# Pacing of the Pool engine's per-tile indirect gathers: pause points and their semaphore thresholds

A Trainium2 kernel in raw Bass, reviewed for correctness before it was run.

## The reference

~~~python
import numpy as np
import jax
import jax.numpy as jnp
def _softmax(x, axis=-1):
    return jax.nn.softmax(x, axis=axis)
def _gelu(x):
    return jax.nn.gelu(x, approximate=True)
def _silu(x):
    return jax.nn.silu(x)
def _sigmoid(x):
    return jax.nn.sigmoid(x)
def _layernorm(x, axis=-1, eps=1e-05):
    m = jnp.mean(x, axis=axis, keepdims=True)
    v = jnp.var(x, axis=axis, keepdims=True)
    return (x - m) / jnp.sqrt(v + eps)
def _scatter_add(tgt, idx, src, axis=0):
    return tgt.at[idx].add(src)
def _segment_sum(src, seg, n):
    return jax.ops.segment_sum(src, seg, n)
kernel_name = 'mk_gnn_preln_d1_gnn_r8_5e6148'
def setup_inputs(seed: int=0):
    np.random.seed(seed)
    _w = jnp.asarray
    def _rec_inputs():
        import jax
        import jax.numpy as jnp
        _gk = jax.random.key(seed)
        x = -0.0005121 + 1.001 * jax.random.normal(jax.random.fold_in(_gk, 1), (12500, 32), jnp.float32)
        src = jax.random.randint(jax.random.fold_in(_gk, 2), (400000,), 0, 12500, jnp.int32)
        dst = jax.random.randint(jax.random.fold_in(_gk, 3), (400000,), 0, 12500, jnp.int32)
        _o = jnp.argsort(dst, stable=True)
        src = src[_o]
        dst = dst[_o]
        edge_attr_16 = 0.00012405 + 0.99998 * jax.random.normal(jax.random.fold_in(_gk, 11), (400000, 16), jnp.float32)
        edge_type_8 = jax.random.randint(jax.random.fold_in(_gk, 13), (400000,), 0, 8, jnp.int32)
        node_type_4 = jax.random.randint(jax.random.fold_in(_gk, 14), (12500,), 0, 4, jnp.int32)
        return (x, src, dst, edge_attr_16, edge_type_8, node_type_4)
    x, src, dst, edge_attr_16, edge_type_8, node_type_4 = _rec_inputs()
    def _L0_gnn_setup():
        import jax, jax.numpy as jnp
        import numpy as np
        N = 12500
        E = 200000
        IN = 32
        OUT = 32
        NT = 4
        ET = 8
        ETE = 16
        ED = 16
        EAE = 16
        SLOPE = 0.2
        def _lrelu(v):
            return jnp.where(v >= 0, v, SLOPE * v)
        key = jax.random.key(seed)
        ks = jax.random.split(key, 10)
        x = jax.random.normal(ks[0], (N, IN), jnp.float32)
        edge_index = jax.random.randint(ks[1], (2, E), 0, N)
        node_type = jax.random.randint(ks[2], (N,), 0, NT)
        edge_type = jax.random.randint(ks[3], (E,), 0, ET)
        edge_attr = jax.random.normal(ks[4], (E, ED), jnp.float32)
        s = 1.0 / np.sqrt(IN)
        hetero_w = jax.random.uniform(ks[5], (NT, IN, OUT), jnp.float32, -s, s)
        hetero_b = jnp.zeros((NT, OUT), jnp.float32)
        edge_type_emb = jax.random.normal(ks[6], (ET, ETE), jnp.float32)
        edge_attr_w = jax.random.normal(ks[7], (ED, EAE), jnp.float32) / np.sqrt(ED)
        att_w = jax.random.normal(ks[8], (2 * OUT + ETE + EAE, 1), jnp.float32) * 0.1
        lin_w = jax.random.normal(ks[9], (OUT + EAE, OUT), jnp.float32) / np.sqrt(OUT + EAE)
        return dict(x=x, edge_attr=edge_attr, hetero_w=hetero_w, hetero_b=hetero_b, edge_type_emb=edge_type_emb, edge_attr_w=edge_attr_w, att_w=att_w, lin_w=lin_w, edge_index=edge_index, node_type=node_type, edge_type=edge_type)
    _L0_gnn_all = _L0_gnn_setup()
    _L0_gnn_in = {k: v for k, v in _L0_gnn_all.items() if k in ('hetero_w', 'hetero_b', 'edge_type_emb', 'edge_attr_w', 'att_w', 'lin_w')}
    del _L0_gnn_all
    return {'x': x, 'src': src, 'dst': dst, 'edge_attr_16': edge_attr_16, 'edge_type_8': edge_type_8, 'node_type_4': node_type_4, 'L0_gnn_hetero_w': _L0_gnn_in['hetero_w'], 'L0_gnn_hetero_b': _L0_gnn_in['hetero_b'], 'L0_gnn_edge_type_emb': _L0_gnn_in['edge_type_emb'], 'L0_gnn_edge_attr_w': _L0_gnn_in['edge_attr_w'], 'L0_gnn_att_w': _L0_gnn_in['att_w'], 'L0_gnn_lin_w': _L0_gnn_in['lin_w']}
def reference(x, src, dst, edge_attr_16, edge_type_8, node_type_4, L0_gnn_hetero_w, L0_gnn_hetero_b, L0_gnn_edge_type_emb, L0_gnn_edge_attr_w, L0_gnn_att_w, L0_gnn_lin_w):
    import jax
    import jax.numpy as jnp
    def _L0_gnn_ref(x, edge_attr, hetero_w, hetero_b, edge_type_emb, edge_attr_w, att_w, lin_w, edge_index, node_type, edge_type):
        import jax, jax.numpy as jnp
        import numpy as np
        N = 12500
        E = 200000
        IN = 32
        OUT = 32
        NT = 4
        ET = 8
        ETE = 16
        ED = 16
        EAE = 16
        SLOPE = 0.2
        def _lrelu(v):
            return jnp.where(v >= 0, v, SLOPE * v)
        xl = jnp.einsum('ni,nio->no', x, hetero_w[node_type]) + hetero_b[node_type]
        src, dst = (edge_index[0], edge_index[1])
        ete = _lrelu(edge_type_emb[edge_type])
        eae = _lrelu(edge_attr @ edge_attr_w)
        x_i = xl[dst]
        x_j = xl[src]
        alpha = _lrelu(jnp.concatenate([x_i, x_j, ete, eae], axis=-1) @ att_w)
        amax = jax.ops.segment_max(alpha, dst, num_segments=N)
        alpha = jnp.exp(alpha - amax[dst])
        denom = jax.ops.segment_sum(alpha, dst, num_segments=N)
        alpha = alpha / (denom[dst] + 1e-16)
        msg = jnp.concatenate([x_j, eae], axis=-1) @ lin_w * alpha
        out = jax.ops.segment_sum(msg, dst, num_segments=N)
        return out
    edge_index = jnp.stack([src, dst])
    h = jnp.maximum(_layernorm(x, axis=-1), 0.0)
    x = x + _L0_gnn_ref(h, edge_attr_16, L0_gnn_hetero_w, L0_gnn_hetero_b, L0_gnn_edge_type_emb, L0_gnn_edge_attr_w, L0_gnn_att_w, L0_gnn_lin_w, edge_index, node_type_4, edge_type_8)
    return x
_drawn_inputs = setup_inputs
def setup_inputs(seed=0):
    import zlib
    import numpy as np
    out = dict(_drawn_inputs(seed))
    spreads = {'L0_gnn_hetero_b': (0.0, 0.1)}
    factors = {'L0_gnn_edge_type_emb': 4.747}
    for name, (base, spread) in spreads.items():
        noise = np.random.default_rng([zlib.crc32(name.encode()), seed]).standard_normal(out[name].shape)
        drawn = base * np.exp(spread * noise) if base else spread * noise
        out[name] = jnp.asarray(drawn.astype(out[name].dtype))
    for name, factor in factors.items():
        out[name] = (out[name] * factor).astype(out[name].dtype)
    return out
~~~

## The kernel before

This version passed the check below.

Parts that the change does not touch are left out, as marked.

~~~python
import concourse.bass as bass
from concourse import mybir
from contextlib import ExitStack
N_NODES = 12500
N_EDGES = 400000
F_IN = 32
F_EDGE = 16
N_NODE_TYPES = 4
N_EDGE_TYPES = 8
SLOPE = 0.2
P = 128
EPP = N_EDGES // P
NPP = -(-N_NODES // P)
N_PAD = P * NPP
T = 25
CHUNKS = EPP // T
U = 5
ITERS = CHUNKS // U
TURNS = (11,)
BLOCK = 5
BPC = T // BLOCK
N_BLOCKS = N_EDGES // BLOCK
NO_ROWS = 10
DIGITS = (98, 4, 4, 8, 8)
DIGIT_AT = (0, 98, 102, 106, 114)
KD = sum(DIGITS)
LO = 128
PICK_T = 4
PICKS = -(-T // PICK_T)
TS = (4, 3, 4, 3, 4)
TS_BEFORE = (0, 4, 7, 11, 14)
TS_ITER = sum(TS)
TSM = max(TS)
SEL = CHUNKS * TSM
G = 5
TG = T // G
YW = F_IN + 2
NG = 7
GN = NPP // NG
VW = F_IN + 1
RW = F_IN + 3
META = 2 * T + 1
BIG = 3.0e38
OUT_OF = -float(2 ** 126)
ROUND = 12582912.0
N7 = 7
NODE_ITERS = NPP // N7
WARM_UP = 14
MB = N7 * N_NODE_TYPES
def gnn_kernel(nc, x, meta, dst_rows, dst_tmajor, type_tmajor, sel_src, row_edges, row_last, edge_attr_t, node_type,
               hetero_wT, hetero_bT, edge_type_emb, edge_attr_w, att_w, lin_w, out):
    fp32, bf16, i32 = mybir.dt.float32, mybir.dt.bfloat16, mybir.dt.int32
    ALU, ACT, AX = mybir.AluOpType, mybir.ActivationFunctionType, mybir.AxisListType
    ds = bass.ds
    table_dram = nc.dram_tensor("table_dram", (N_PAD, YW), fp32, kind="Internal").ap()
    digit_dram = nc.dram_tensor("digit_dram", (len(DIGITS), CHUNKS, T * P), bf16, kind="Internal").ap()
    score_dram = nc.dram_tensor("score_dram", (N_PAD,), fp32, kind="Internal").ap()
    sel_code_dram = nc.dram_tensor("sel_code_dram", (CHUNKS, TSM * P), mybir.dt.float16, kind="Internal").ap()
    rows_dram = nc.dram_tensor("rows_dram", (N_EDGES + N_PAD * BLOCK, RW), fp32, kind="Internal").ap()
    rows_pm = rows_dram[0:N_EDGES, :].rearrange("(p e) f -> p e f", p=P)
    rows_after = rows_dram[1:N_EDGES + 1, :].rearrange("(p e) f -> p e f", p=P)
    node_rows = rows_dram[N_EDGES:N_EDGES + N_PAD * BLOCK, :].rearrange("(p n) f -> p n f", p=P)
    row_blocks = rows_dram.rearrange("(b j) f -> b (j f)", j=BLOCK)
    ctx = ExitStack()
    with ctx:
        def sb(name, shape, dt=fp32):
            return ctx.enter_context(nc.sbuf_tensor(name, shape, dt))
        def sem(name):
            return ctx.enter_context(nc.semaphore(name))
        ident = sb("ident", [P, P])
        part = sb("part", [P, 1])
        free98 = sb("free98", [P, NPP])
        free128 = sb("free128", [P, P])
        half128 = sb("half128", [P, P])
        node_id = sb("node_id", [P, NPP])
        part_group = sb("part_group", [P, NG])
        group_row = sb("group_row", [MB, N7])
        group_sel = sb("group_sel", [MB, N7])
        types8 = sb("types8", [P, N_EDGE_TYPES])
        scores_w = sb("scores_w", [F_IN, YW])
        het_wT = sb("het_wT", [F_IN, P])
        het_bT = sb("het_bT", [F_IN, N_NODE_TYPES])
        node_w = sb("node_w", [P, YW])
        het_bT7 = sb("het_bT7", [F_IN, N7, N_NODE_TYPES])
        node_b = sb("node_b", [MB, YW])
        node_b7 = sb("node_b7", [MB, N7, YW])
        attr_w = sb("attr_w", [G * F_EDGE, G * F_EDGE])
        msg_w = sb("msg_w", [G * F_EDGE, G * VW])
        emb = sb("emb", [P, N_EDGE_TYPES, F_EDGE])
        emb_act = sb("emb_act", [P, N_EDGE_TYPES, F_EDGE])
        att_type = sb("att_type", [P, F_EDGE])
        type_score = sb("type_score", [P, N_EDGE_TYPES])
        parts = sb("parts", [P, 3, NG, VW * GN], bf16)
        x_sb = parts[:].rearrange("p k g m -> p (k g m)").bitcast(fp32)[:, 0:NPP * F_IN].rearrange(
            "p (n f) -> p n f", f=F_IN)
        h = sb("h", [P, NPP, F_IN])
        node_buf = sb("node_buf", [P, NPP * RW])
        table = node_buf[:, 0:NPP * YW].rearrange("p (n f) -> p n f", f=YW)
        def in_node_buf(at, shape, parts=P):
            size = shape[0] * shape[1]
            return node_buf[0:parts, at:at + size].rearrange("p (a b) -> p a b", b=shape[1])
        stat = sb("stat", [P, 4, NPP])
        ntype = sb("ntype", [P, NPP], i32)
        ntype_f = sb("ntype_f", [P, NPP])
        tmask = sb("tmask", [P, NPP, N_NODE_TYPES])
        hm = [sb(f"hm{k}", [P, N7, P]) for k in range(2)]
        hmask = [sb(f"hmask{k}", [P, MB]) for k in range(2)]
        hmT = [sb(f"hmT{k}", [P, N7 * P]) for k in range(2)]
        maskT = [sb(f"maskT{k}", [MB, P]) for k in range(2)]
        s_node = sb("s_node", [P, NPP])
        s_full = sb("s_full", [P, LO])
        s_rest = sb("s_rest", [P, LO])
        s_dst = sb("s_dst", [P, 3, LO], bf16)
        lo_digit = [sb(f"lo_digit{k}", [P, LO]) for k in range(3)]
        out_of = sb("out_of", [P, LO])
        row_base = sb("row_base", [P, 6])
        row_code = sb("row_code", [P, 1])
        digit_pen = sb("digit_pen", [P, 3])
        type_col = sb("type_col", [P, 1])
        type_row = sb("type_row", [P, N_EDGE_TYPES])
        dst_f = sb("dst_f", [P, EPP])
        hi_f = sb("hi_f", [P, EPP])
        dst_i = hi_f[:].bitcast(i32)
        meta_sb = [sb(f"meta{u}", [P, META], i32) for u in range(U)]
        attr_sb = [sb(f"attr{u}", [G * F_EDGE, TG * P]) for u in range(U)]
        hib_sb = [sb(f"hib{u}", [P, T * P], bf16) for u in range(U)]
        gath = [sb(f"gath{u}", [P, T, YW]) for u in range(U)]
        rows = [sb(f"rows{u}", [P, T, RW]) for u in range(U)]
        onehot = sb("onehot", [P, T * P], bf16)
        digit_i = node_buf[:, 0:EPP].bitcast(i32)
        digit_b = [onehot[:, 0:EPP], *(b[:, 0:EPP] for b in hib_sb[1:])]
        type_i = h[:].rearrange("p n f -> p (n f)")[:, 0:EPP].bitcast(i32)
        eae_s = in_node_buf(0, [2, TG * P // 2], G * F_EDGE)
        eae = in_node_buf(TG * P, [2, TG * P // 2], G * F_EDGE)
        dstc = [sb(f"dstc{u}", [P, T + 1]) for u in range(U)]
        hic = [sb(f"hic{u}", [P, BPC]) for u in range(U)]
        loc = [sb(f"loc{u}", [P, BPC]) for u in range(U)]
        sign_hi = hi_f[:, 0:BPC * P // 2].bitcast(bf16).rearrange("p (t m) -> p t m", m=P)
        sign_lo = hi_f[:, BPC * P // 2:BPC * (P + NPP) // 2].bitcast(bf16).rearrange("p (t m) -> p t m", m=NPP)
        pen = sb("pen", [P, T])
        dscore = sb("dscore", [P, T])
        msg = in_node_buf(2 * TG * P, [T, VW])
        alpha = sb("alpha", [P, T])
        mrun = sb("mrun", [P, T + 1])
        args = sb("args", [P, 2, T])
        wts = sb("wts", [P, 2, T])
        terms = in_node_buf(2 * TG * P + T * VW, [VW, T + 1])
        keep = sb("keep", [P, VW, T + 1])
        sums = sb("sums", [P, VW, T + 1])
        sel_code = sb("sel_code", [P, SEL], mybir.dt.float16)
        sel_node = sb("sel_node", [P, SEL])
        code_sb = [dst_f[:, (NG + u) * (TSM * P // 2):(NG + u + 1) * (TSM * P // 2)].bitcast(mybir.dt.float16)
                   for u in range(U)]
        sel_onehot = dst_f[:, 0:NG * TSM * P // 2].bitcast(bf16).rearrange("p (g e) -> p g e", g=NG)
        sel_mask = sb("sel_mask", [P, TSM, GN])
        sel_prod = h[:].rearrange("p n f -> p (n f)")[:, T * NPP:T * NPP + VW * GN].rearrange("p (f n) -> p f n", n=GN)
        table_group = [table[:, g * GN:(g + 1) * GN, 0:VW].rearrange("p n f -> p f n") for g in range(NG)]
        part_rest = [b[:].rearrange("p a b -> p (a b)")[:, 0:VW * GN].rearrange("p (f n) -> p f n", n=GN)
                     for b in (*rows, *hm)]
        def part_of(k, g):
            return parts[:, k, g, :].rearrange("p (f n) -> p f n", n=GN)
        last_in_buf = [(buf.rearrange("p (n j f) -> p n j f", j=BLOCK, f=RW), n) for buf, n in (
            *((b[:].bitcast(fp32)[:, 0:9 * BLOCK * RW], 9) for b in hib_sb),
            (dst_f[:, 0:17 * BLOCK * RW], 17), (hi_f[:, 0:17 * BLOCK * RW], 17),
            (node_buf[:, 0:19 * BLOCK * RW], 19))][::-1]
        last_at = [sum(n for _, n in last_in_buf[0:k]) for k in range(len(last_in_buf) + 1)]
        is_node = hm[0][:].rearrange("p a b -> p (a b)")[:, 0:NPP * (BLOCK + 1)].rearrange("p (n j) -> p n j", j=BLOCK + 1)
        is_last = hm[1][:].rearrange("p a b -> p (a b)")[:, 0:NPP * BLOCK].rearrange("p (n j) -> p n j", j=BLOCK)
        no_rows = gath[0][:].rearrange("p a b -> p (a b)")[:, 0:NO_ROWS * RW].rearrange("p (n f) -> p n f", f=RW)
        sel_tmp = [h[:].rearrange("p n f -> p (n f)")[:, k * 2 * SEL:(k + 1) * 2 * SEL] for k in range(3)]
        differ = sb("differ", [P, P], bf16)
        sign_sums = sb("sign_sums", [P, NPP])
        sign_parts = sb("sign_parts", [P, 3, NPP], bf16)
        cnt = sb("cnt", [P, NPP])
        pos = sb("pos", [P, NPP], i32)
        redge_i = sb("redge_i", [P, 4], i32)
        redge = sb("redge", [P, 4])
        rlast_i = sb("rlast_i", [P, P], i32)
        rlast = sb("rlast", [P, P])
        head = sb("head", [P, 8])
        head_idx = sb("head_idx", [P, 2], i32)
        own = sb("own", [P, RW])
        tails = sb("tails", [P, RW])
        contrib = sb("contrib", [P, P])
# ... lines 185 to 198 left out
        def bank(name, n=1):
            return ctx.enter_context(nc.psum_tensor(name, [P, n, 512], fp32))
# ... lines 201 to 255 left out
        hib_in = [sem(f"hib_in{u}") for u in range(U)]
        gathered = [sem(f"gathered{u}") for u in range(U)]
        stored = [sem(f"stored{u}") for u in range(U)]
        attr_mm = sem("attr_mm")
# ... lines 260 to 265 left out
        picked = sem("picked")
        args_ready = sem("args_ready")
        exp_done = sem("exp_done")
        keep_ready = sem("keep_ready")
        sums_ready = sem("sums_ready")
        rows_sums = sem("rows_sums")
        head_idx_ready = sem("head_idx_ready")
        own_in = sem("own_in")
        tails_in = sem("tails_in")
        mtail_mm = sem("mtail_mm")
        targs_ready = sem("targs_ready")
        texp_done = sem("texp_done")
        wtailT_mm = sem("wtailT_mm")
        wtailT_sb = sem("wtailT_sb")
        tsum_mm = sem("tsum_mm")
        joined_ready = sem("joined_ready")
        falls_ready = sem("falls_ready")
        falls_mm = sem("falls_mm")
        unsorted_ready = sem("unsorted_ready")
        pos_ready = sem("pos_ready")
        join_step = sem("join_step")
        merge_step = sem("merge_step")
        last_step = sem("last_step")
        node_rows_ready = sem("node_rows_ready")
        node_rows_out = sem("node_rows_out")
        sp_turns = sem("sp_turns")
        tile_in = sem("tile_in")
        merge_keys = sem("merge_keys")
        merge_keys_mm = sem("merge_keys_mm")
        merge_idx_ready = sem("merge_idx_ready")
        node_in = sem("node_in")
        merge_args = sem("merge_args")
        merge_exp = sem("merge_exp")
        merge_wT_mm = sem("merge_wT_mm")
        merge_wT_sb = sem("merge_wT_sb")
        merge_sum_mm = sem("merge_sum_mm")
        merge_row_ready = sem("merge_row_ready")
        merge_out = sem("merge_out")
        joined_out = sem("joined_out")
        last_in = [sem(f"last_in{k}") for k in range(len(last_in_buf))]
        out_ready = sem("out_ready")
        out_done = sem("out_done")
        def count(n):
            return n + 1
        def selected(i, u):
            return i * TS_ITER + TS_BEFORE[u]
        def start_at_one(eng, *sems):
            for s in sems:
                eng.sem_inc(s, 1)
        def is_unsorted(eng):
            eng.wait_ge(unsorted_ready, 1)
            return eng.value_load(unsorted_i[0:1, 0:1], min_val=0, max_val=1)
        block = ctx.enter_context(nc.Block())
        @block.sync
        def _(sp):
            def load_hib(c, u):
                for k, (n, at) in enumerate(zip(DIGITS, DIGIT_AT)):
                    sp.dma_start(hib_sb[u][at:at + n, :], digit_dram[k, ds(c, 1), :].rearrange("a e -> (a e)")
                                 .partition_broadcast(n)).then_inc(hib_in[u], 16)
            def load_code(c, u):
                sp.dma_start(code_sb[u], sel_code_dram[ds(c, 1), :].rearrange("a e -> (a e)")
                             .partition_broadcast(P)).then_inc(code_in[u], 16)
            def load_attr(c, u):
                sp.dma_start(attr_sb[u][:], edge_attr_t[:, ds(c, 1), :].rearrange("k a m -> k (a m)")).then_inc(
                    attr_in[u], 16)
            sp.dma_start(x_sb, x).then_inc(x_in, 16)
            sp.dma_start(ntype[:], node_type).then_inc(x_in, 16)
            for dst, src in ((scores_w[:, 0:F_IN], lin_w[0:F_IN, :]),
                             (scores_w[:, F_IN:F_IN + 1], att_w[F_IN:2 * F_IN, :]),
                             (scores_w[:, F_IN + 1:F_IN + 2], att_w[0:F_IN, :]),
                             (het_wT[:], hetero_wT), (het_bT[:], hetero_bT),
                             (emb[:], edge_type_emb.partition_broadcast(P)),
                             (att_type[:], att_w[2 * F_IN:2 * F_IN + F_EDGE, 0].partition_broadcast(P)),
                             (redge_i[:], row_edges), (rlast_i[:], row_last.partition_broadcast(P))):
                sp.dma_start(dst, src).then_inc(weights_in, 16)
            sp.dma_start(dst_i, dst_tmajor).then_inc(dst_in, 16)
            for u in range(U):
                sp.dma_start(meta_sb[u][:], meta[:, u, :]).then_inc(meta_in[u], 16)
            sp.wait_ge(zeroed, 2)
            for g in range(G):
                k = slice(g * F_EDGE, (g + 1) * F_EDGE)
                sp.dma_start(attr_w[k, k], edge_attr_w).then_inc(diag_in, 16)
                sp.dma_start(msg_w[k, g * VW:g * VW + F_IN], lin_w[F_IN:F_IN + F_EDGE, :]).then_inc(diag_in, 16)
                sp.dma_start(msg_w[k, g * VW + F_IN:(g + 1) * VW],
                             att_w[2 * F_IN + F_EDGE:2 * F_IN + 2 * F_EDGE, :]).then_inc(diag_in, 16)
            for u in range(U):
                load_attr(u, u)
            sp.wait_ge(tab_sb, NODE_ITERS + 2)
            sp.dma_start(table_dram.rearrange("(p n) f -> p n f", p=P), table).then_inc(table_out, 16)
            sp.wait_ge(s_node_ready, 1)
            sp.dma_start(score_dram.rearrange("(p n) -> p n", p=P), s_node[:]).then_inc(s_node_out, 16)
            sp.dma_start(type_i, type_tmajor).then_inc(type_in, 16)
            sp.dma_start(dst_f[:].bitcast(i32), dst_rows).then_inc(dst_in, 16)
            sp.wait_ge(s_node_out, 16)
            sp.dma_start(s_full[0:DIGITS[0], :], score_dram.rearrange("(p n) -> p n", n=LO)).then_inc(s_full_in, 16)
            for k in range(len(DIGITS)):
                sp.wait_ge(digit_ready, k + 1)
                sp.dma_start(digit_dram[k].rearrange("c (a b) -> (c a b)", a=1).rearrange("(p e) -> p e", p=P),
                             digit_b[k]).then_inc(digits_out, 16)
            sp.dma_start(sel_tmp[0].bitcast(i32), sel_src).then_inc(sel_in, 16)
            sp.wait_ge(digits_out, 16 * len(DIGITS))
            for u in range(U):
                load_hib(u, u)
            sp.wait_ge(codes_ready, 1)
            sp.dma_start(sel_code_dram.rearrange("c (a b) -> (c a b)", a=1).rearrange("(p e) -> p e", p=P),
                         sel_code[:]).then_inc(codes_out, 16)
            sp.wait_ge(codes_out, 16)
            sp.wait_ge(head_counted, 1)
            for u in range(U):
                load_code(u, u)
            with sp.Fori(1, ITERS) as i:
                for u in range(U):
                    sp.wait_ge(sums_ready, count(i * U + u + 1 - U))
                    sp.dma_start(meta_sb[u][:], meta[:, ds(i * U + u, 1), :].rearrange("p a m -> p (a m)")).then_inc(
                        meta_in[u], 16)
                    load_hib(i * U + u, u)
                    load_code(i * U + u, u)
                    load_attr(i * U + u, u)
            for u in range(U):
                sp.wait_ge(stored[u], 16 * ITERS + 1)
            flag = is_unsorted(sp)
            sp.wait_ge(sel_mm, count(ITERS * TS_ITER))
            sp.dma_start(x_sb, x).then_inc(x_in, 16)
            with sp.If(flag < 1):
                sp.dma_start(tails[:], rows_pm[:, EPP - 1, :]).then_inc(tails_in, 16)
                sp.wait_ge(tails_in, 16)
            with sp.If(flag >= 1):
                sp.wait_ge(node_rows_out, 16)
                with sp.Fori(0, EPP) as t:
                    sp.dma_start(tile_rows[:], rows_pm[:, ds(t, 1), :].rearrange("p a f -> p (a f)")).then_inc(
                        tile_in, 16)
                    sp.dma_start(next_row[:], rows_after[:, ds(t, 1), VW:RW].rearrange("p a f -> p (a f)")).then_inc(tile_in, 16)
                    sp.wait_ge(merge_row_ready, t + 1)
                    sp.sem_inc(sp_turns, 1)
            for k in range(len(last_in_buf)):
                n = slice(last_at[k], last_at[k + 1])
                sp.wait_ge(out_ready, k + 1)
                sp.dma_start(out[:, n, :], h[:, n, :]).then_inc(out_done, 16)
            sp.wait_ge(out_done, 16 * len(last_in_buf))
            sp.wait_ge(table_out, 16)
        @block.gpsimd
        def _(pool):
            nc.gpsimd.memset(attr_w[:], 0.0).then_inc(zeroed, 1)
            nc.gpsimd.memset(msg_w[:], 0.0).then_inc(zeroed, 1)
            nc.gpsimd.memset(ident[:], 0.0).then_inc(consts, 1)
            pool.wait_ge(consts, 1)
            nc.gpsimd.affine_select(out=ident[:], in_=ident[:], compare_op=ALU.not_equal, fill=1.0, base=0,
                                    pattern=[[-1, P]], channel_multiplier=1).then_inc(consts, 1)
            for tile, base, step, mult in ((part, 0, 0, 1), (free98, 0, 1, 0), (free128, 0, 1, 0),
                                           (node_id, 0, 1, NPP), (types8, 0, 1, 0),
                                           (group_row, 0, -N_NODE_TYPES, 1),
                                           (part_group, 0, P, 1)):
                nc.gpsimd.iota(tile[:], [[step, tile.shape[1]]], base=base, channel_multiplier=mult,
                               allow_small_or_imprecise_dtypes=True).then_inc(consts, 1)
            for k, pattern in enumerate(([[1, 4], [0, 32]], [[0, 4], [1, 4], [0, 8]], [[0, 16], [1, 8]])):
                nc.gpsimd.iota(lo_digit[k][:], pattern, base=0, channel_multiplier=0,
                               allow_small_or_imprecise_dtypes=True).then_inc(consts, 1)
            pool.wait_ge(table_out, 16)
            pool.wait_ge(node_rows_out, 16)
            with pool.Fori(0, ITERS) as i:
                for u in range(U):
                    pool.wait_ge(meta_in[u], (i + 1) * 16)
                    pool.sem_inc(gather_turns, 1)
                    for t in range(T - TS[u]):
                        if t in TURNS:
                            pool.wait_ge(gathered[u], i * (16 * (T - TS[u])) + 16 * t)
                            pool.sem_inc(gather_turns, 1)
                        nc.gpsimd.indirect_dma_start(
                            gath[u][:, t, :], None, table_dram,
                            bass.IndirectOffsetOnAxis(ap=meta_sb[u][:, t:t + 1], axis=0)).then_inc(gathered[u], 16)
            for u in range(U):
                pool.wait_ge(stored[u], 16 * ITERS + 1)
            flag = is_unsorted(pool)
            with pool.If(flag < 1):
                pool.wait_ge(head_idx_ready, 1)
                nc.gpsimd.indirect_dma_start(own[:], None, rows_dram,
                                             bass.IndirectOffsetOnAxis(ap=head_idx[:, 0:1], axis=0)).then_inc(own_in, 16)
                pool.wait_ge(joined_ready, 1)
                nc.gpsimd.indirect_dma_start(rows_dram, bass.IndirectOffsetOnAxis(ap=head_idx[:, 1:2], axis=0),
                                             joined[:], None, bounds_check=N_EDGES - 1, oob_is_err=False).then_inc(
                    joined_out, 16)
                pool.wait_ge(joined_out, 16)
            with pool.If(flag >= 1):
                pool.wait_ge(node_rows_out, 16)
                with pool.Fori(0, EPP) as t:
                    pool.wait_ge(merge_idx_ready, t + 1)
                    pool.sem_inc(gather_turns, 1)
                    nc.gpsimd.indirect_dma_start(
                        own[:], None, rows_dram,
                        bass.IndirectOffsetOnAxis(ap=merge_idx[:, 0:1], axis=0)).then_inc(node_in, 16)
                    pool.wait_ge(merge_row_ready, t + 1)
                    pool.sem_inc(gather_turns, 1)
                    nc.gpsimd.indirect_dma_start(
                        rows_dram, bass.IndirectOffsetOnAxis(ap=merge_idx[:, 1:2], axis=0), joined[:], None,
                        bounds_check=N_EDGES + N_PAD * BLOCK - 1, oob_is_err=False).then_inc(merge_out, 16)
                    pool.wait_ge(merge_out, t * 16 + 16)
                    pool.sem_inc(gather_turns, 1)
            pool.wait_ge(pos_ready, 1)
            for k, (buf, w) in enumerate(last_in_buf):
                for n in range(w):
                    nc.gpsimd.indirect_dma_start(
                        buf[:, n, :, :].rearrange("p j f -> p (j f)"), None, row_blocks,
                        bass.IndirectOffsetOnAxis(ap=pos[:, last_at[k] + n:last_at[k] + n + 1], axis=0)).then_inc(
                        last_in[k], 16)
        @block.scalar
        def _(act):
            start_at_one(act, hmT_sb, rows_sums, *stored)
            act.wait_ge(node_rows_ready, 1)
            act.dma_start(node_rows.rearrange("p (a n) f -> p a (n f)", n=NO_ROWS),
                          no_rows.rearrange("p n f -> p (n f)").unsqueeze(1).broadcast_to(
                              [P, NPP * BLOCK // NO_ROWS, NO_ROWS * RW])).then_inc(node_rows_out, 16)
            act.wait_ge(node_w_mm, 1)
            nc.scalar.copy(node_w[:], ps_misc[:, 0, 0:YW])
            nc.scalar.copy(node_b[:], ps_misc[0:MB, 0, YW:2 * YW]).then_inc(node_w_sb, 1)
            act.wait_ge(var_ready, 1)
            nc.scalar.sqrt(stat[:, 3, :], stat[:, 2, :]).then_inc(dev_ready, 1)
            with act.Fori(0, NODE_ITERS // 2) as i:
                for k in range(2):
                    n = i * 2 + k
                    act.wait_ge(hmT_mm, n + 1)
                    act.wait_ge(tab_mm, n + 1)
                    for b, w in enumerate((4 * P, 3 * P)):
                        last = nc.scalar.copy(hmT[k][:, b * 4 * P:b * 4 * P + w], ps_hmT[k][:, b, 0:w])
                    last.then_inc(hmT_sb, 1)
            act.wait_ge(tab_sb, NODE_ITERS + 2)
            for g in range(NG):
                nc.scalar.copy(part_of(0, g), table_group[g]).then_inc(part_copied, 1)
            for g in range(NG):
                act.wait_ge(rest_ready, g + 1)
                nc.scalar.copy(part_of(1, g), part_rest[g]).then_inc(part_copied, 1)
            for g in range(NG):
                act.wait_ge(rest_ready, NG + g + 1)
                last = nc.scalar.copy(part_of(2, g), part_rest[g])
            last.then_inc(parts_ready, 1)
            act.wait_ge(parts_ready, 1)
            act.wait_ge(head_counted, 1)
            act.wait_ge(table_out, 16)
            def scale_attr(c):
                act.wait_ge(attr_mm, c + 1)
                act.wait_ge(eae_ready, count(c))
                nc.scalar.mul(eae_s, ps_attr[0:G * F_EDGE, :, 0:TG * P // 2], SLOPE).then_inc(eae_scaled, 1)
            def chunk(i, u, final):
                c = i * U + u
                act.wait_ge(places_ready, c + 1)
                act.wait_ge(signs_mm, count(c))
                for t in range(BPC):
                    nc.scalar.activation(sign_hi[:, t, :], half128[:], ACT.Sign, bias=hic[u][:, t:t + 1],
                                         scale=-1.0)
                    last = nc.scalar.activation(sign_lo[:, t, :], half128[:, 0:NPP], ACT.Sign,
                                                bias=loc[u][:, t:t + 1], scale=-1.0)
                last.then_inc(signs_ready, 1)
                act.wait_ge(args_ready, c + 1)
                nc.scalar.activation(wts[:], args[:], ACT.Exp).then_inc(exp_done, 1)
                act.wait_ge(stored[u], i * 16 + 1)
                nc.scalar.copy(rows[u][:, :, VW], mrun[:, 1:T + 1])
                nc.scalar.copy(rows[u][:, :, VW + 1], dstc[u][:, 1:T + 1])
                act.wait_ge(exp_done, c + 1)
                act.wait_ge(sums_ready, count(c))
                nc.scalar.copy(keep[:, :, 1:T + 1], wts[:, 1:2, :].broadcast_to([P, VW, T])).then_inc(
                    keep_ready, 1)
                if not final:
                    scale_attr(c + 1)
                act.wait_ge(sums_ready, count(c + 1))
                nc.scalar.copy(rows[u][:, :, 0:VW], sums[:, :, 1:T + 1].rearrange("p f t -> p t f")).then_inc(
                    rows_sums, 1)
                act.wait_ge(rows_sums, count(c + 1))
                act.dma_start(rows_pm[:, ds(c * T, T), :], rows[u][:]).then_inc(stored[u], 16)
            scale_attr(0)
            with act.Fori(0, ITERS - 1) as i:
                for u in range(U):
                    chunk(i, u, False)
            for u in range(U):
                chunk(ITERS - 1, u, u == U - 1)
            flag = is_unsorted(act)
            with act.If(flag < 1):
                act.wait_ge(targs_ready, 1)
                nc.scalar.activation(wtail[:], mtail[:], ACT.Exp)
                nc.scalar.activation(fix[:, 2:3], fix[:, 1:2], ACT.Exp).then_inc(texp_done, 1)
            with act.If(flag >= 1):
                with act.Fori(0, EPP) as t:
                    act.wait_ge(merge_args, t + 1)
                    nc.scalar.activation(wtail[:], mtail[:], ACT.Exp)
                    nc.scalar.activation(fix[:, 2:3], fix[:, 1:2], ACT.Exp).then_inc(merge_exp, 1)
        @block.tensor
        def _(pe):
            pe.sem_inc(tab_mm, 2)
            start_at_one(pe, pick_mm, msg_mm, sel_mm, signs_mm)
            pe.wait_ge(weights_in, 9 * 16)
            nc.tensor.matmul(ps_misc[:, 0, 0:YW], het_wT[:], scores_w[:], start=True, stop=True)
            pe.wait_ge(node_b7_ready, 1)
            nc.tensor.matmul(ps_misc[0:MB, 0, YW:2 * YW], het_bT7[:].rearrange("f a b -> f (a b)"), scores_w[:],
                             start=True, stop=True).then_inc(node_w_mm, 1)
            pe.wait_ge(consts, 2)
            pe.wait_ge(node_w_sb, 1)
            pe.wait_ge(node_b7_ready, 2)
            def transposes(n, k):
                pe.wait_ge(hm_ready, n + 1)
                if not isinstance(n, int) or n:
                    pe.wait_ge(hmT_sb, n)
                    pe.wait_ge(maskT_sb, n)
                nc.tensor.transpose(ps_msg[0:MB, k, 0:P], hmask[k][:], ident[:])
                for j in range(N7):
                    last = nc.tensor.transpose(ps_hmT[k][:, j // 4, j % 4 * P:(j % 4 + 1) * P], hm[k][:, j, :],
                                               ident[:])
                last.then_inc(hmT_mm, 1)
            def products(n, k):
                pe.wait_ge(hmT_sb, count(n + 1))
                pe.wait_ge(maskT_sb, count(n + 1))
                pe.wait_ge(tab_sb, n + 1)
                nc.tensor.matmul(ps_misc[:, k, 0:N7 * YW], maskT[k][:], node_b7[:].rearrange("p a b -> p (a b)"),
                                 start=True, stop=False)
                for j in range(N7):
                    last = nc.tensor.matmul(ps_misc[:, k, j * YW:(j + 1) * YW], hmT[k][:, j * P:(j + 1) * P],
                                            node_w[:], start=False, stop=(j == N7 - 1))
                last.then_inc(tab_mm, 1)
            pe.wait_ge(zeros_ready, 1)
            pe.wait_ge(dev_ready, 1)
            zeros = sums[:].rearrange("p f t -> p (f t)").bitcast(bf16)
            for _ in range(WARM_UP):
                nc.tensor.matmul(ps_pick[:, 0, 0:512], zeros[:, 0:P], zeros[:, 0:512], start=True, stop=True)
            transposes(0, 0)
            with pe.Fori(0, NODE_ITERS // 2 - 1) as i:
                transposes(i * 2 + 1, 1)
                products(i * 2, 0)
                transposes(i * 2 + 2, 0)
                products(i * 2 + 1, 1)
            transposes(NODE_ITERS - 1, 1)
            products(NODE_ITERS - 2, 0)
            products(NODE_ITERS - 1, 1)
            pe.wait_ge(falls_ready, 1)
            nc.tensor.matmul(ps_misc[:, 0, 0:1], before_me[:], falls[:, 0:1], start=True, stop=True).then_inc(
# ... lines 597 to 625 left out
            def chunk(i, u, final):
# ... lines 627 to 655 left out
                if not final:
                    for j in range(3, TS[after[1]]):
                        select(*after, j)
            attr_product(0, 0)
            pe.wait_ge(parts_ready, 1)
            for j in range(TS[0]):
                select(0, 0, j)
            with pe.Fori(0, ITERS - 1) as i:
# ... lines 664 to 693 left out
        def _(dve):
# ... lines 695 to 896 left out
            def select_first(i, u):
                c = i * U + u
                dve.wait_ge(code_in[u], (i + 1) * 16)
                if not isinstance(c, int) or c:
                    dve.wait_ge(sel_mm, count(selected(i, u) - TS[u - 1] + 1))
                select_onehots(u, slice(0, P), sel_first_ready)
            def select_others(i, u):
                c = i * U + u
                dve.wait_ge(sel_mm, count(selected(i, u)))
                select_onehots(u, slice(P, TS[u] * P), sel_onehot_ready)
                return step(v.tensor_tensor(sel_mask[:], sel_node[:, ds(c * TSM, TSM)].unsqueeze(2).broadcast_to(
                    [P, TSM, GN]), free98[:, 0:GN].unsqueeze(1).broadcast_to([P, TSM, GN]), ALU.is_equal))
# ... lines 909 to 929 left out
            def chunk(i, u, at, final):
# ... lines 931 to 953 left out
                if not final:
                    dst_onehot(*after)
                dve.wait_ge(gathered[u], (i + 1) * (16 * (T - TS[u])))
                dve.wait_ge(msg_mm, count(c + 1))
                v.tensor_tensor(msg[:, 0:3 * G, :], gath[u][:, 0:3 * G, 0:VW],
# ... lines 959 to 1004 left out
                if not final:
                    for j in range(3, TS[after[1]]):
                        need(k_take, at)
                        take_product(*after, j)
# ... lines 1009 to 1012 left out
            dst_onehot(0, 0)
            for j in range(TS[0]):
                take_product(0, 0, j)
                need(take_sum(0, 0, j), 0)
            select_first(0, 1)
            before = steps[0]
            STEPS = U * 12 + TS_ITER
# ... lines 1020 to 1064 left out
            with dve.If(flag >= 1):
# ... lines 1066 to 1068 left out
                STEPS = 14
# ... lines 1070 to 1129 left out
def kernel(x, src, dst, edge_attr_16, edge_type_8, node_type_4, L0_gnn_hetero_w, L0_gnn_hetero_b,
# ... lines 1131 to 1167 left out
    for name in list(arrays):
        arrays[name] = np.ascontiguousarray(arrays[name])
        args.append(nc.dram_tensor(name, arrays[name].shape, mybir.dt.from_np(arrays[name].dtype),
                                   kind="ExternalInput").ap())
    out = nc.dram_tensor("out_dram", (P, NPP, F_IN), mybir.dt.float32, kind="ExternalOutput").ap()
# ... lines 1173 to 1176 left out
~~~

## The change

Each chunk gathers 21 or 22 tiles of node rows through indirect DMAs on the Pool queue, and the Pool pauses inside the chunk so that it does not run too far ahead. The change replaces one pause in the middle of a chunk with four evenly spaced ones. Each pause now waits for all gathers but the most recent one, so the queue is not drained at a pause and one transfer overlaps the next batch's issue.

~~~diff
--- before.py
+++ after.py
@@ -15,9 +15,9 @@
 T = 25
 CHUNKS = EPP // T
 U = 5
 ITERS = CHUNKS // U
-TURNS = (11,)
+TURNS = (5, 10, 15, 20)
 BLOCK = 5
 BPC = T // BLOCK
 N_BLOCKS = N_EDGES // BLOCK
 NO_ROWS = 10
@@ -427,9 +427,9 @@
                     pool.wait_ge(meta_in[u], (i + 1) * 16)
                     pool.sem_inc(gather_turns, 1)
                     for t in range(T - TS[u]):
                         if t in TURNS:
-                            pool.wait_ge(gathered[u], i * (16 * (T - TS[u])) + 16 * t)
+                            pool.wait_ge(gathered[u], i * (16 * (T - TS[u])) + 16 * (t - 1))
                             pool.sem_inc(gather_turns, 1)
                         nc.gpsimd.indirect_dma_start(
                             gath[u][:, t, :], None, table_dram,
                             bass.IndirectOffsetOnAxis(ap=meta_sb[u][:, t:t + 1], axis=0)).then_inc(gathered[u], 16)
~~~

## The check

The check is the build for the chip, then a run in the instruction-level simulator with its race detector on. The run must end, and the outputs must be finite and agree with the reference within bounds. The ways it can end:

A. it passes
B. a data race: two accesses to the same memory (SBUF, PSUM or DRAM) that nothing orders, a PSUM bank conflict among them
C. a semaphore race: a wait that different increments can meet, or an increment or clear that is not ordered with a wait and can change what the wait sees
D. deadlock or hang: instructions wait on each other for ever, whether the build finds the cycle, the simulator stops, or the run times out
E. NaN or inf turns up in an output or on the way
F. wrong values: finite, but they differ from the reference by more than the check allows
G. a read of memory that was never written or still holds another tile's data, or an access out of bounds
H. the build refuses the kernel: no space, an operand or instruction that the hardware rules do not allow, or a check of the builder such as low-precision accumulation
I. the chip stops the program with an error

## The review, before the run

**What changed.** Only the Pool gather loop is touched. `TURNS` becomes `(5, 10, 15, 20)`, and the pause threshold drops from `16 * t` to `16 * (t - 1)` above the base `i * (16 * (T - TS[u]))`.

**Base count.** `T - TS[u]` is 21 for u = 0, 2, 4 and 22 for u = 1, 3, so an iteration adds 336 or 352 to `gathered[u]`. Iteration i starts a chunk only after `pool.wait_ge(meta_in[u], (i + 1) * 16)`. For i ≥ 1 the matching load sits behind SP's `sums_ready` wait for the previous use of u. That step follows DVE's `dve.wait_ge(gathered[u], (i + 1) * (16 * (T - TS[u])))`. All old increments have therefore landed before the new chunk, and the base is exact.

**Inside a chunk (least trusted place).**
- Before: at t = 11 exactly 11 gathers had been issued and the wait asked for 176. Only the complete set of increments could meet it.
- After, at t = 5: gathers 0 to 4 are issued, worth up to 80, and the wait asks for 64.
- After, at t = 10, 15 and 20: 144 of 160, 224 of 240 and 304 of 320.
- Each new wait can be met without one gather's worth of increments, and nothing in the code says which gather is missing.

The gathers carry no wait on one another, and all of them do `.then_inc(gathered[u], 16)` on one semaphore. The Trainium skill's DMA page says SDMA engines finish independently, each posting its own increment, and that two DMAs in flight on one semaphore can fill each other's count. Being on one queue does not order their completion. At t = 5, gathers 1 to 4 can supply the 64 while gather 0 is still writing, or the 64 can be a mix. This is a wait that different increments can meet, 4 × 125 = 500 times in a run. The other DMA waits visible here ask for everything issued so far: `9 * 16` on `weights_in`, `16 * len(DIGITS)` on `digits_out`, `t * 16 + 16` on `merge_out`.

**Does data depend on the partial wait?** No. The consumer of `gath[u]` waits for the full 336 or 352. `meta_sb[u]` is reloaded only after `sums_ready`. The early pass exposes no stale row, so a memory race or wrong values would not be the first symptom. The objection is to the semaphore use itself.

**Deadlock.** Every threshold is below what has already been issued (64 < 80, up to 304 < 320). All four t values are below 21, so each pause is reached in each chunk. No cycle appears.

**Queue depth.** A pause leaves at most one gather outstanding, and at most five follow before the next pause. Across a chunk boundary it is 1 + 2 + 5 = 8 (gathers 20 and 21, then 0 to 4). The old schedule could have 11 + 11 = 22 in flight, so descriptor pressure falls.

**`gather_turns`.** It now receives 5 increments per chunk, 625 in all, against 250. No visible wait reads it. The merge branch already adds up to 3 × 3125, so the magnitude is not new.

**Build, shapes, numerics.** Offsets, tiles, dtypes and arithmetic are unchanged. The threshold is still an affine expression of the loop variable. Uninitialised reads and bounds are as in the passing version.

**Remaining doubt.** If the detector treats completions on the single Pool queue as FIFO, the thresholds become determinate and the kernel passes.

Chances: A 25%, B 4%, C 65%, D 2%, E 0.5%, F 1%, G 0.5%, H 1.5%, I 0.5%.

Forecast: C

## The result

The version failed with a semaphore race.

~~~text
SemaphoreRace: Pool (I-491) waits for semaphore $165 gathered0 >= 64, which can be met by Pool (I-473) (incremented it to 16), Pool (I-476) (incremented it to 32), Pool (I-479) (incremented it to 48), Pool (I-482) (incremented it to 64) and also by Pool (I-476) (incremented it to 32), Pool (I-479) (incremented it to 48), Pool (I-482) (incremented it to 64), Pool (I-485) (incremented it to 80): on hardware the wait may pass after either.
~~~

## The repair

A later version passed the same check. Against the failing version:

~~~diff
--- before.py
+++ after.py
@@ -10,19 +10,19 @@
 SLOPE = 0.2
 P = 128
 EPP = N_EDGES // P
 NPP = -(-N_NODES // P)
 N_PAD = P * NPP
 T = 25
 CHUNKS = EPP // T
 U = 5
 ITERS = CHUNKS // U
-TURNS = (5, 10, 15, 20)
+TURNS = (8, 15)
 BLOCK = 5
 BPC = T // BLOCK
 N_BLOCKS = N_EDGES // BLOCK
 NO_ROWS = 10
 DIGITS = (98, 4, 4, 8, 8)
 DIGIT_AT = (0, 98, 102, 106, 114)
 KD = sum(DIGITS)
 LO = 128
 PICK_T = 4
@@ -422,19 +422,19 @@
                                allow_small_or_imprecise_dtypes=True).then_inc(consts, 1)
             pool.wait_ge(table_out, 16)
             pool.wait_ge(node_rows_out, 16)
             with pool.Fori(0, ITERS) as i:
                 for u in range(U):
                     pool.wait_ge(meta_in[u], (i + 1) * 16)
                     pool.sem_inc(gather_turns, 1)
                     for t in range(T - TS[u]):
                         if t in TURNS:
-                            pool.wait_ge(gathered[u], i * (16 * (T - TS[u])) + 16 * (t - 1))
+                            pool.wait_ge(gathered[u], i * (16 * (T - TS[u])) + 16 * t)
                             pool.sem_inc(gather_turns, 1)
                         nc.gpsimd.indirect_dma_start(
                             gath[u][:, t, :], None, table_dram,
                             bass.IndirectOffsetOnAxis(ap=meta_sb[u][:, t:t + 1], axis=0)).then_inc(gathered[u], 16)
             for u in range(U):
                 pool.wait_ge(stored[u], 16 * ITERS + 1)
             flag = is_unsorted(pool)
             with pool.If(flag < 1):
                 pool.wait_ge(head_idx_ready, 1)
~~~

## Which parts matter

Each of these was run through the same check:

- only the part of the repair at lines 19 to 19 (from `TURNS = (5, 10, 15, 20)`) of the failing version: failed with a semaphore race, as before
- only the part of the repair at lines 431 to 431 (from `pool.wait_ge(gathered[u], i * (16 * (T - TS[u])) + 16 * (t - 1))`) of the failing version: passed the check

## Why

**The fault.** In the Pool loop the gathers of one chunk all end in `.then_inc(gathered[u], 16)`, and between two pauses no gather waits for another. The pause inside the chunk now asks for less than has been issued:

`pool.wait_ge(gathered[u], i * (16 * (T - TS[u])) + 16 * (t - 1))`

**Arithmetic of the message.** `TS[0]` is 4, so a chunk of u = 0 has 25 − 4 = 21 gathers and adds 336 per iteration. With `TURNS = (5, 10, 15, 20)`, a threshold of 64 on `gathered0` fits only i = 0 and t = 5: 0 × 336 + 16 × 4 = 64. By that point gathers t = 0 to 4 have been issued, so 5 × 16 = 80 increments are on their way.

The message lists those five as I-473, I-476, I-479, I-482 and I-485, with running values 16 to 80. The wait at I-491 can be met by the first four, which leaves the last outstanding. It can also be met by the last four, which leaves the first outstanding. The threshold therefore does not say which gathers have landed, and that is what the tool reports.

The threshold looks right only if the gathers finish in the order of issue, so that 64 means that t = 0 to 3 are complete. No line here makes them finish so. The Trainium skill's page "DMA: Bandwidth & Descriptors" states that one issuing queue does not give that order, and that DMAs in flight on a shared semaphore can fill each other's count.

The other pauses have the same form: 144 of 160, 224 of 240 and 304 of 320 above the base. The message names only the first.

**What the repair does.** The line that matters is the threshold, changed back to `16 * t`. At t gathers issued and 16 × t demanded, every increment issued so far in the chunk is needed. Only one set of increments can meet the wait, and passing it means that all of them have landed. This is a cure: the ambiguity is gone, at the price of draining the chunk's gathers at each pause.

The runs of parts decide it:
- The threshold line alone, with the four pauses kept, passed.
- The change to `TURNS = (8, 15)` alone failed with a semaphore race as before. There the waits would ask for 112 of 128 and 224 of 240.

In these runs the threshold decided the result, not which of the two sets of pauses was used. `TURNS = (8, 15)` may be a choice of pacing, but no timing is shown.

**Not settled.** Keeping one gather in flight across a pause would need a count that one set of increments alone can meet, for example gathers spread over two semaphores. That is not run. The run with `TURNS = (8, 15)` shows that the checker also reports a pause other than the one at t = 5, but its message is not printed, so nothing shown tells whether it would have reported the pauses at t = 10, 15 and 20 once the first was gone.

## On a chip

The early pass is real on a chip: the Trainium skill's page "DMA: Bandwidth & Descriptors" says that DMAs sharing one semaphore can meet a count before the earlier one has fully landed. In the code shown it would spoil no data, because the DVE waits for the full `(i + 1) * (16 * (T - TS[u]))` before it reads `gath[u]`, and the pause only paces the Pool. That no harm follows rests on the visible lines; some DVE and PE lines are left out, and no run on a chip is shown.

## The review in hindsight

The review was right. The deciding step was to set each threshold against what had been issued by then ("gathers 0 to 4 are issued, worth up to 80, and the wait asks for 64"), and then to find no wait between the gathers. It also separated the semaphore's ambiguity from the data by finding the full-count wait before `gath[u]` is read, which kept it from choosing a data race.

There is one real flaw, in a side argument. "A pause leaves at most one gather outstanding" contradicts its own remark that "the 64 can be a mix". Sixteen missing increments can be spread over several of the gathers issued so far in the chunk, so the figure of 8 in flight at a chunk boundary holds only if completion is in order. The review should have bounded the missing increments instead of the gathers. The forecast did not rest on this.

The doubt it left open, that the detector might treat the single Pool queue as in order, is closed by the message: it lists a set in which I-473, the first gather, is the one not counted.

## What to carry to other kernels

When a change lowers a wait's threshold, or lets one more transfer stay in flight, write down the increments that can have been issued by that point and the number demanded. If the demand is smaller and the increments come from DMAs that nothing orders, several sets can meet the wait, even on one issuing queue. Demand the full count that can have been issued by then. Moving such waits or changing their number did not help here: other pause points with the same threshold form still failed, and the failing version's four passed with the full count.
